# A change to a kernel

A Trainium2 kernel in raw Bass. Each change is traced through the code before it is run; then its result is given, and at the end why.

## The inputs

The reference program's inputs, by name, type and shape:

~~~text
x: float32 [8, 512, 256]
ctx_1024: float32 [8, 64, 256]
mask_Bx1x1xS2_ff0: float32 [8, 1, 1, 64]
L0_xattn_wq: float32 [256, 256]
L0_xattn_bq: float32 [256]
L0_xattn_wk: float32 [256, 256]
L0_xattn_bk: float32 [256]
L0_xattn_wv: float32 [256, 256]
L0_xattn_bv: float32 [256]
L0_xattn_wo: float32 [256, 256]
L0_xattn_bo: float32 [256]
L0_ffn_w_router: float32 [256]
L0_ffn_w_block: float32 [256, 256]
L1_xattn_Wq: float32 [256, 256]
L1_xattn_bq: float32 [256]
L1_xattn_Wk: float32 [256, 256]
L1_xattn_bk: float32 [256]
L1_xattn_Wv: float32 [256, 256]
L1_xattn_bv: float32 [256]
L1_xattn_Wo: float32 [256, 256]
L1_xattn_bo: float32 [256]
L1_ffn_gate_w: float32 [8, 256]
L1_ffn_gate_up_proj: float32 [8, 2048, 256]
L1_ffn_down_proj: float32 [8, 256, 1024]
~~~

## The kernel

This version passes the check below. Parts that the changes do not touch are left out, as marked.

~~~python
from contextlib import ExitStack
import numpy as np
import concourse.bass as bass
from concourse import mybir
P = 128
B, S, D = 8, 512, 256
SK = 64
H, DH = 16, 16
T = B * S
TJ = S // P
KD = D // P
HH = H // KD
QH = HH // 2
NPAIR = H // 2
PH = NPAIR // 2
GP = 2
NG = NPAIR // GP
KEEP = int(S * 0.75)
E, F = 8, 1024
FC = F // P
TOPK = 2
TT = 256
MINT = 2
PAD = TT
CAP = T + MINT * TT
NTMAX = T * TOPK // TT + MINT * E
ROW = D + E + 1
NEG = -1.0e9
EPS = 1e-5
SCALE = float(DH) ** -0.5
C_ID = 0
C_TRI = C_ID + P
C_BD = C_TRI + P
C_HALF = C_BD + QH
C_TRI8 = C_HALF + 2
C_BASE = C_TRI8 + (E + 1) * E
C_N = C_BASE + E
def build(nc, x_in, ctxT_in, maskr_in, maskc_in, w_in, bcol_in, bv_in, bo_in, wb_in, wr_in, gate_in, gu_in, dn_in,
          const_in, sel_in, tok_in, pad_in, zero_in, out):
    f32, f32r, bf16, i32 = mybir.dt.float32, mybir.dt.float32r, mybir.dt.bfloat16, mybir.dt.int32
    ALU, ACT, AX = mybir.AluOpType, mybir.ActivationFunctionType, mybir.AxisListType
    slots = nc.dram_tensor("slots", [E * CAP, ROW], f32).ap()
# ... lines 43 to 45 left out
    def sb(name, shape, dt, c=None):
        return (c or ctx).enter_context(nc.sbuf_tensor(name, shape, dt))
    def sem(name):
        return ctx.enter_context(nc.semaphore(name))
    def asf(ap):
        return ap.bitcast(f32)
    with ctx:
        bank = [ctx.enter_context(nc.psum_tensor(f"bank{i}", [P, 512], f32)) for i in range(8)]
# ... lines 54 to 62 left out
        with att:
# ... lines 64 to 133 left out
            with ExitStack() as cx:
                chi = a("chi", [P, KD * B * 2 * SK], f32r, cx)
                clo = a("clo", [P, KD * B * 2 * SK], f32r, cx)
            xh = a("xh", [P, KD, S], f32r)
            xl = a("xl", [P, KD, S], f32r)
            qq = [a(f"qq{p}", [P, KD, 2, S], f32r) for p in range(2)]
            g = type("Sems", (), {k: sem(k) for k in (
                "x0_in x_in const_in w0_in w1_in w2_in pool_ready setup v_ready mask_ready c_hi w_hi "
                "w_lo kv_ps k_hi k_lo v_done bn stats ln_act rstd_act newton rstd xn_ready x2_ready "
                "xT_ps xT_hi xT_lo x2T_ps x2T_hi x2T_lo q_ps q_hi q_lo s_ps max_done max_twice mT_ps m_hi m_lo "
                "st_ps exp_done pv_ps rec_done ctx_f cT_ps ctx_hi ctx_lo o_ps x_bo x_new kb_in kblk passed_v passed_a "
                "passed_p ones f_ps gelu srow_ps srow sc_ps score cmp cnt_ps keep_ok x_skip1 x_skip ffn_x lg_ps lg_sb exps "
                "sel_b pos_ps slot_read slot_ok xrow_ok rows_left scattered0 scattered1 x_out bounds_ok route counts "
# ... lines 147 to 150 left out
                def loop(n0, layer, side):
                    with eng.Fori(0, 2) as i:
                        for par in range(2):
                            step(i * 2 + (n0 + par), par, layer, layer, layer, side, side)
# ... lines 155 to 164 left out
            def tiles(n, layer, j=0, w=TJ):
                return ds(n * TJ + (j - layer * B * TJ), w)
            def xt(n, layer, j):
                return x[:, tiles(n, layer, j, 1), :].rearrange("p o d -> p (o d)")
            LO, HI = slice(0, P // 2), slice(P // 2, P)
            QUARTERS = ((LO, 0, LO, HI), (HI, 1, HI, LO))
            def layer_of(side):
                return 0 if side == "ffn" else 1
            def pad_slots(eng, half):
                eng.wait_ge(g.bounds_ok, 1)
                with eng.Fori(0, E // 2) as e:
                    r = eng.value_load(bounds[0:1, ds(e * 2 + (E + 1 + half), 1)], min_val=0, max_val=E * CAP - PAD)
                    eng.dma_start(slots[ds(r, PAD), :], pad_in[0:PAD, :]).then_inc(g.pads, 16)
# ... lines 178 to 183 left out
                                 x_in[b * S:(b + 1) * S, :].rearrange("(t p) d -> p t d", p=P)).then_inc(g.x0_in, 16)
                sp.dma_start(wraw[1][:], w_in[1]).then_inc(g.w2_in, 16)
                sp.dma_start(wbraw[:], wb_in).then_inc(g.w1_in, 16)
                sp.dma_start(wrraw[:], wr_in).then_inc(g.w1_in, 16)
                sp.dma_start(bo[:], bo_in).then_inc(g.w1_in, 16)
                sp.dma_start(gt[:], gate_in).then_inc(g.w1_in, 16)
                sp.dma_start(tokid[:], tok_in).then_inc(g.w1_in, 16)
                for b in range(2, B):
                    sp.dma_start(x[:, b * TJ:(b + 1) * TJ, :],
                                 x_in[b * S:(b + 1) * S, :].rearrange("(t p) d -> p t d", p=P)).then_inc(g.x_in, 16)
                sp.dma_start(out[T:T + MINT * TT, :], zero_in).then_inc(g.x_out, 16)
                with sp.Fori(0, E) as e:
                    sp.dma_start(slots[ds(e * CAP + PAD, (MINT - 1) * TT), :], pad_in[PAD:MINT * TT, :]).then_inc(g.padded, 16)
                def keys_in(n, par):
                    sp.wait_ge(g.kblk, n + 1)
                    for q, src in enumerate((LO, HI)):
                        for dst in (LO, HI):
                            sp.dma_start(asf(kb[par][dst, :, :, q, :]), asf(kt[src, :, :, :])).then_inc(g.kb_in, 16)
                def x_to_out(n):
                    sp.wait_ge(g.x_new, n * 2 + 3)
                    sp.dma_start(out[ds(n * S - B * S, S), :].rearrange("(t p) d -> p t d", p=P),
                                 x[:, tiles(n, 1), :]).then_inc(g.x_out, 16)
                keys_in(0, 0)
                def step(n, par, cur, nxt, nn, side, prev):
                    if nxt is not None:
                        keys_in(n + 1, 1 - par)
                    if side == "moe":
                        x_to_out(n - 1)
                    if side == "moe" and prev == "ffn":
                        sp.wait_ge(g.o_ps, 2 * B)
                        sp.dma_start(graw[:], gu_in[0]).then_inc(g.graw_in, 16)
                        sp.dma_start(draw[:], dn_in[0]).then_inc(g.graw_in, 16)
                pipeline(sp, step)
                x_to_out(NB2 - 1)
                pad_slots(sp, 0)
                sp.wait_ge(g.x_out, (B + 1) * 16)
            @block.gpsimd
            def _(pool):
                pool.memset(mm[:].bitcast(i32), 0)
                pool.memset(mkr[:].bitcast(i32), 0)
                pool.memset(mx[:], 0.0)
                pool.memset(oneb[:], 1.0)
                pool.memset(epst[:], EPS).then_inc(g.pool_ready, 1)
                def keys(n, par, layer):
                    if isinstance(n, int) and n == 0:
                        pool.wait_ge(g.k_lo, 2 * KD)
                        pool.wait_ge(g.v_done, 2 * B)
                        pool.wait_ge(g.const_in, 96)
                    else:
                        pool.wait_ge(g.mT_ps, n)
                        pool.wait_ge(g.kb_in, n * 64)
                        pool.sem_inc(g.passed_p, 1)
                    if isinstance(n, int) and n < 2:
                        pool.tensor_copy(vb[par][:, :, :, DH:DH + 1], const[:, C_HALF:C_HALF + 2].unsqueeze(1).unsqueeze(3).to_broadcast([P, NPAIR, 2, 1]))
                    for part in range(2):
                        for c in range(KD):
                            pool.tensor_tensor(
                                kt[:, part, c, :].rearrange("p (h k) -> p h k", h=QH),
                                asf(k_lay[layer][part][:, c, ds(n * SK - layer * B * SK, SK)]).unsqueeze(1).to_broadcast([P, QH, SK]),
                                const[:, C_BD:C_BD + QH].unsqueeze(2).to_broadcast([P, QH, SK]), ALU.mult)
                    if layer:
                        pool.tensor_copy(mkb[par][:], mkc[:, ds(n - B, 1)])
                    pool.tensor_tensor(vb[par][:, :, :, 0:DH],
                                       v_lay[layer][:, ds(n - layer * B, 1), :, :].rearrange("p o a d -> p (o a) d").unsqueeze(2).to_broadcast([P, NPAIR, 2, DH]),
                                       const[:, C_HALF:C_HALF + 2].unsqueeze(1).unsqueeze(3).to_broadcast([P, NPAIR, 2, DH]),
                                       ALU.mult).then_inc(g.kblk, 1)
                def update(m, par):
                    xb, n2 = x[:, tiles(m, 0), :], x2[par][:, :, 0:D]
                    pool.wait_ge(g.keep_ok, m + 1)
                    pool.wait_ge(g.gelu, m * 2 + 2)
                    pool.tensor_tensor(n2, n2, keep[:, 1, :].unsqueeze(2).to_broadcast([P, TJ, D]), ALU.mult).then_inc(g.x_skip1, 1)
                    pool.tensor_tensor(gl[:], gl[:], keep[:, 0, :].unsqueeze(2).to_broadcast([P, TJ, D]), ALU.mult).then_inc(g.x_skip1, 1)
                    pool.wait_ge(g.x_skip1, m * 2 + 1)
                    pool.sem_inc(g.passed_p, 1)
                    pool.tensor_tensor(xb, xb, n2, ALU.add).then_inc(g.x_skip, 1)
                    pool.wait_ge(g.x_skip, m + 1)
                    pool.sem_inc(g.passed_p, 1)
                    pool.tensor_tensor(xb, xb, gl[:], ALU.add).then_inc(g.ffn_x, 1)
                def add_bo(n, layer):
                    pool.wait_ge(g.xn_ready, n + 1)
                    xb = x[:, tiles(n, layer), :]
                    pool.sem_inc(g.passed_p, 1)
                    pool.tensor_tensor(xb, xb, bo[:, layer, :].unsqueeze(1).to_broadcast([P, TJ, D]), ALU.add).then_inc(g.x_bo, 1)
                def scatter(m, par):
                    pool.wait_ge(g.slot_ok, m - (B - 1))
                    pool.wait_ge(g.xrow_ok, m - (B - 1))
                    pool.sem_inc(g.passed_p, 1)
                    for kk in range(TOPK):
                        for j in range(TJ):
                            pool.indirect_dma_start(slots, bass.IndirectOffsetOnAxis(ap=si[par][:, kk, j:j + 1], axis=0),
                                                    x2[par][:, j, :], None).then_inc(scattered[par], 16)
                    pool.wait_ge(scattered[par], (m - (B + par)) * (TOPK * TJ * 8) + TOPK * TJ * 16)
                    pool.sem_inc(g.rows_left, 1)
# ... lines 277 to 282 left out
                def step(n, par, cur, nxt, nn, side, prev):
                    if nxt is not None:
                        keys(n + 1, 1 - par, nxt)
                    if prev == "ffn":
                        update(n - 2, par)
                    if prev == "moe":
                        pool.wait_ge(g.padded, E * 16)
                        scatter(n - 2, par)
                    if nn is not None:
                        add_bo(n + 2, nn)
# ... lines 293 to 296 left out
            def _(act):
# ... lines 298 to 305 left out
                def rstd(c, t):
                    act.wait_ge(g.stats, c + 1)
                    act.activation(rs[:, 0, t], mv[:, t, 1], ACT.Ln, bias=epst[:, 0:1]).then_inc(g.ln_act, 1)
                    act.wait_ge(g.ln_act, c + 1)
                    act.activation(rs[:, 1, t], rs[:, 0, t], ACT.Exp, scale=-0.5).then_inc(g.rstd_act, 1)
                def normed(n, c, layer, t0=0):
                    act.wait_ge(g.rstd, c + 1)
                    act.sem_inc(g.passed_a, 1)
                    for j in range(TJ):
                        ins = act.activation(xn[:, j, :], xt(n, layer, j), ACT.Identity, bias=rs[:, 4, t0 + j:t0 + j + 1],
                                             scale=rs[:, 3, t0 + j:t0 + j + 1])
                    ins.then_inc(g.xn_ready, 1)
                def normed2(m, par, side, c, first):
                    act.wait_ge(g.rstd, c + 1)
                    if side == "moe":
                        act.wait_ge(g.rows_left, m - (B - 1))
                        act.wait_ge(g.x_skip, B - 1 if first else B)
                    elif not first:
                        act.wait_ge(g.x_skip, m - 1)
                    act.sem_inc(g.passed_a, 1)
                    for j in range(TJ):
                        t = slice(TJ + j, TJ + j + 1)
                        ins = act.activation(x2[par][:, j, 0:D], xt(m, layer_of(side), j), ACT.Identity, bias=rs[:, 4, t], scale=rs[:, 3, t])
                    ins.then_inc(g.x2_ready, 1)
                def xT(n):
                    for c in range(KD):
                        act.wait_ge(g.xT_ps, n * KD + (c + 1))
                        act.activation(xh[:, c, :], bank[c][:], ACT.Copy).then_inc(g.xT_hi, 1)
                def x2T_hi(m, side):
                    if side == "moe":
                        act.wait_ge(g.ffn_x, B)
                    for c in range(KD):
                        act.wait_ge(g.x2T_ps, m * KD + (c + 1))
                        act.activation(xh[:, c, :] if side == "ffn" else x2T[:, c, :], bank[4 + c][:], ACT.Copy).then_inc(g.x2T_hi, 1)
                def q_hi(n, par, layer):
                    for c in range(KD):
                        act.wait_ge(g.q_ps, n * KD + (c + 1))
                        for rows, q, hi, lo in QUARTERS:
                            ins = act.activation(qq[par][hi, c, q, :], bank[c][rows, :], ACT.Identity, bias=bcol[rows, layer, 0, c:c + 1])
                        ins.then_inc(g.q_hi, 1)
                def m_hi(n):
                    act.wait_ge(g.mT_ps, n + 1)
                    act.activation(mm[0:64, :], bank[2][0:64, :], ACT.Copy, scale=-1.0).then_inc(g.m_hi, 1)
                def exps(n, par, layer, pairs):
                    for p in pairs:
                        act.wait_ge(g.st_ps, n * NPAIR + (p + 1))
                        act.activation(pr[:, p, :], bank[4 + p % 2][:], ACT.Exp, scale=SCALE,
                                       bias=mkb[par][:, 0:1] if layer else 0.0).then_inc(g.exp_done, 1)
                def ctx_hi(n):
                    for c in range(KD):
                        act.wait_ge(g.cT_ps, n * KD + (c + 1))
                        act.activation(ch[:, c, :], bank[6 + c][:], ACT.Copy).then_inc(g.ctx_hi, 1)
                def gelu(m, first):
                    if not first:
                        act.wait_ge(g.ffn_x, m)
                    for i, u in enumerate((1, 0)):
                        act.wait_ge(g.f_ps, m * 2 + (i + 1))
                        act.activation(gl[:, 2 * u:2 * u + 2, :].rearrange("p t d -> p (t d)"), bank[2 + u][:],
                                       ACT.Gelu_apprx_tanh).then_inc(g.gelu, 1)
                    act.preload_act_table_set("natural_log_exp_and_others")
                def srow_copy(m):
                    act.wait_ge(g.srow_ps, m + 1)
                    act.activation(srow[:], bank[2][:], ACT.Copy).then_inc(g.srow, 1)
                def ex_(m):
                    act.wait_ge(g.lg_sb, m - (B - 1))
                    act.activation(ex[:], es[:], ACT.Exp).then_inc(g.exps, 1)
                act.wait_ge(g.w0_in, 48)
                act.activation(chi[:], craw[:], ACT.Copy).then_inc(g.c_hi, 1)
                act.activation(w_lay[0][0][:], wraw[0][:], ACT.Copy).then_inc(g.w_hi, 1)
                act.wait_ge(g.w2_in, 16)
                act.activation(w_lay[1][0][:], wraw[1][:], ACT.Copy).then_inc(g.w_hi, 1)
                act.wait_ge(g.pool_ready, 1)
                rstd(0, slice(0, 2 * TJ))
                normed(0, 0, 0)
                for layer in range(2):
                    if layer:
                        act.wait_ge(g.const_in, 96)
                        act.activation(sel[:], selraw[:], ACT.Copy)
                        act.wait_ge(g.w1_in, 80)
                        act.activation(wrh[:], wrraw[:], ACT.Copy)
                        act.activation(wbh[:], wbraw[:], ACT.Copy).then_inc(g.wb_hi, 1)
                    for c in range(KD):
                        act.wait_ge(g.kv_ps, layer * (KD + B) + c + 1)
                        act.activation(k_lay[layer][0][:, c, :], bank[c][:], ACT.Identity,
                                       bias=bcol[:, layer, 1, c:c + 1]).then_inc(g.k_hi, 1)
                xT(0)
                normed(1, 0, 0, TJ)
                q_hi(0, 0, 0)
                m_hi(0)
                act.sem_inc(g.exp_done, 2)
                act.wait_ge(g.mask_ready, 1)
                def step(n, par, cur, nxt, nn, side, prev):
                    exps(n, par, cur, (0, 1))
                    if nxt is not None:
                        xT(n + 1)
                    exps(n, par, cur, (2, 3))
                    rstd(n + 1, slice(0 if nn is not None else TJ, 2 * TJ if side else TJ))
                    if nxt is not None:
                        q_hi(n + 1, 1 - par, nxt)
                    if prev == "moe":
                        ex_(n - 2)
                    exps(n, par, cur, (4, 5))
                    exps(n, par, cur, (6, 7))
                    if side:
                        normed2(n - 1, 1 - par, side, n + 1, prev != side or isinstance(n, int) and n == 2)
                    if nn is not None:
                        normed(n + 2, n + 1, nn)
                    if side:
                        x2T_hi(n - 1, side)
                    ctx_hi(n)
                    if nxt is not None:
                        m_hi(n + 1)
                    elif side == "moe":
                        ex_(n - 1)
                    if side == "ffn":
                        srow_copy(n - 1)
                        gelu(n - 1, prev is None)
                pipeline(act, step)
                rstd(NB2 + 1, slice(TJ, 2 * TJ))
                normed2(NB2 - 1, 1, "moe", NB2 + 1, False)
                x2T_hi(NB2 - 1, "moe")
                ex_(NB2 - 1)
                pad_slots(act, 1)
            @block.tensor
            def _(pe):
                def three(o, ahi, alo, bhi, blo):
                    n = len(ahi)
                    for c in range(n):
                        pe.matmul(o, ahi[c], bhi[c], start=c == 0, stop=False)
                        pe.matmul(o, ahi[c], blo[c], start=False, stop=False)
                        ins = pe.matmul(o, alo[c], bhi[c], start=False, stop=c == n - 1)
                    return ins
                def chunks(t, *rest):
                    return [t[(slice(None), k) + rest] for k in range(KD)]
                def wts(layer, i, cols=slice(None)):
                    return [[w_lay[layer][p][:, i, k, cols] for k in range(KD)] for p in range(2)]
                def transposes(src, b0, done):
                    for c in range(KD):
                        for j in range(TJ):
                            ins = pe.transpose(bank[b0 + c][:, j * P:(j + 1) * P], src[:, j, c * P:(c + 1) * P], ident[:])
                        ins.then_inc(done, 1)
                def tr(n):
                    pe.wait_ge(g.xn_ready, n + 1)
                    transposes(xn, 0, g.xT_ps)
                def tr2(m, par):
                    pe.wait_ge(g.x2_ready, m + 1)
                    transposes(x2[par], 4, g.x2T_ps)
                def q_proj(n, layer):
                    pe.wait_ge(g.xT_lo, n * KD + KD)
                    for c in range(KD):
                        wh, wl = wts(layer, 0, slice(c * P, (c + 1) * P))
                        three(bank[c][:], wh, wl, chunks(xh), chunks(xl)).then_inc(g.q_ps, 1)
                def maxima(n, par, layer, units):
                    for u in units:
                        j, c = u // KD, u % KD
                        pe.wait_ge(g.max_done, n * TJ * KD + (u + 1))
                        if layer:
                            pe.matmul(bank[2 + c][:], mrow, mkr[:, ds(n * SK - B * SK, SK)].unsqueeze(1).to_broadcast([P, HH, SK]),
                                      start=True, stop=False)
                        for q in range(2):
                            ins = pe.matmul(bank[2 + c][:, q * QH * SK:(q + 1) * QH * SK], qq[par][:, c, q, j * P:(j + 1) * P],
                                            kb[par][:, 0, c, q, :], start=not layer, stop=not layer or q == 1)
                        ins.then_inc(g.s_ps, 1)
                def maxima_T(n):
                    pe.wait_ge(g.max_twice, n + 1)
                    for j in range(TJ):
                        ins = pe.transpose(bank[2][:, j * P:(j + 1) * P], mx[:, j:j + 2, :].rearrange("p a b -> p (a b)"), ident[:])
                    ins.then_inc(g.mT_ps, 1)
                def scores(n, par, pairs):
                    for p in pairs:
                        c, q, o = p // PH, p % PH // 2, p % 2 * P
                        pe.wait_ge(g.exp_done, n * NPAIR + (p + 1))
                        for part in range(2):
                            pe.matmul(bank[4 + p % 2][:], kb[par][:, part, c, q, o:o + P], qq[par][:, c, q, :], start=part == 0, stop=False)
                    if pairs[0] == 0:
                        pe.wait_ge(g.m_lo, n + 1)
                    for p in pairs:
                        pe.matmul(bank[4 + p % 2][:], sel[:, p * P:(p + 1) * P], mm[:], start=False, stop=True).then_inc(g.st_ps, 1)
                def values(n, par, i):
                    pe.wait_ge(g.exp_done, n * NPAIR + (GP * (i + 1) + 2))
                    if i >= 2:
                        pe.wait_ge(g.ctx_f, n * NG + (i - 1))
                    W = 2 * (DH + 1)
                    for t in range(TJ):
                        for j in range(GP):
                            p = i * GP + j
                            ins = pe.matmul(bank[6 + i % 2][:, (t * GP + j) * W:(t * GP + j + 1) * W], pr[:, p, t * P:(t + 1) * P],
                                            vb[par][:, p, :, :], start=True, stop=True)
                    ins.then_inc(g.pv_ps, 1)
                def ctx_T(n):
                    pe.wait_ge(g.ctx_f, n * NG + NG)
                    transposes(cf, 6, g.cT_ps)
                def out_proj(n, layer):
                    pe.wait_ge(g.ctx_lo, n * KD + KD)
                    wh, wl = wts(layer, 3)
                    for u in range(2):
                        for t in range(2):
                            j = slice((2 * u + t) * P, (2 * u + t + 1) * P)
                            ins = three(bank[u][:, t * D:(t + 1) * D], chunks(ch, j), chunks(cl, j), wh, wl)
                        ins.then_inc(g.o_ps, 1)
                def ffn_mm(m):
                    for u in (1, 0):
                        if u == 0:
                            pe.wait_ge(g.srow, m + 1)
                        for t in range(2):
                            j = slice((2 * u + t) * P, (2 * u + t + 1) * P)
                            ins = three(bank[2 + u][:, t * D:(t + 1) * D], chunks(xh, j), chunks(xl, j), chunks(wbh), chunks(wbl))
                        ins.then_inc(g.f_ps, 1)
                def router(m):
                    pe.wait_ge(g.x2T_lo, m * KD + KD)
                    three(bank[2][:], chunks(wrh), chunks(wrl), chunks(xh), chunks(xl)).then_inc(g.srow_ps, 1)
                def router_T(m):
                    pe.wait_ge(g.srow, m + 1)
                    for j in range(TJ):
                        ins = pe.transpose(bank[6][:, j * P:(j + 1) * P], srow[:, j * P:(j + 1) * P], ident[:])
                    ins.then_inc(g.sc_ps, 1)
                def count(m):
                    pe.wait_ge(g.gelu, m * 2 + 2)
                    pe.wait_ge(g.cmp, m * 2 + 2)
                    for i in range(TJ):
                        for j in range(TJ):
                            pe.matmul(bank[3][:, i:i + 1], cmp1[:, j, i * P:(i + 1) * P], oneb[:, 0:1], start=j == 0, stop=False)
                        ins = pe.matmul(bank[3][:, i:i + 1], cmp2[:, i, :], oneb[:, 0:1], start=False, stop=True)
                    ins.then_inc(g.cnt_ps, 1)
                def gates(m):
                    pe.wait_ge(g.x2T_hi, m * KD + KD)
                    for j in range(TJ):
                        for k in range(KD):
                            ins = pe.matmul(bank[2][:, j * E:(j + 1) * E], x2T[:, k, j * P:(j + 1) * P], gt[:, k, :],
                                            start=k == 0, stop=k == KD - 1)
                    ins.then_inc(g.lg_ps, 1)
                def positions(m):
                    pe.wait_ge(g.sel_b, m - (B - 1))
                    for j in range(TJ):
                        for i in range(j):
                            pe.matmul(bank[3][:, j * E:(j + 1) * E], oneb[:], pickb[:, i, :], start=i == 0, stop=False)
                        pe.matmul(bank[3][:, j * E:(j + 1) * E], trib[:], pickb[:, j, :], start=j == 0, stop=True)
                    for i in range(TJ):
                        ins = pe.matmul(bank[3][:, TJ * E:(TJ + 1) * E], oneb[:], pickb[:, i, :], start=i == 0, stop=i == TJ - 1)
                    ins.then_inc(g.pos_ps, 1)
                for layer in range(2):
                    pe.wait_ge(g.w_lo, layer + 1)
                    if layer:
                        pe.wait_ge(g.k_lo, KD)
                    cview = lambda t: [t[:, k * B * 2 * SK:(k + 1) * B * 2 * SK].rearrange("p (b r s) -> p b r s", r=2, s=SK)[:, :, 0, :] for k in range(KD)]
                    for c in range(KD):
                        wh, wl = wts(layer, 1, slice(c * P, (c + 1) * P))
                        three(bank[c][:], wh, wl, cview(chi), cview(clo)).then_inc(g.kv_ps, 1)
                    wh, wl = wts(layer, 2)
                    for b in range(B):
                        if layer or b >= 4:
                            pe.wait_ge(g.v_done, layer * B + b - 3)
                        dup = lambda t: [t[:, (k * B + b) * 2 * SK:(k * B + b + 1) * 2 * SK] for k in range(KD)]
                        three(bank[4 + b % 4][:, 0:D], dup(chi), dup(clo), wh, wl).then_inc(g.kv_ps, 1)
                pe.wait_ge(g.k_lo, 2 * KD)
                tr(0)
                q_proj(0, 0)
                pe.wait_ge(g.q_lo, KD)
                pe.wait_ge(g.kblk, 1)
                pe.wait_ge(g.kb_in, 64)
                maxima(0, 0, 0, range(TJ * KD))
                maxima_T(0)
                pe.wait_ge(g.v_done, 2 * B)
                def step(n, par, cur, nxt, nn, side, prev):
                    pe.wait_ge(g.q_lo, n * KD + KD)
                    scores(n, par, (0, 1))
                    pe.wait_ge(g.x_new, n * 2 + 1)
                    if nxt is not None:
                        tr(n + 1)
                    scores(n, par, (2, 3))
                    if prev == "ffn":
                        pe.wait_ge(g.score, n - 1)
                    values(n, par, 0)
                    if prev == "moe" and nn is None:
                        positions(n - 2)
                    if nxt is not None:
                        q_proj(n + 1, nxt)
                    scores(n, par, (4, 5))
                    values(n, par, 1)
                    if prev == "ffn":
                        count(n - 2)
                    if prev == "moe" and nn is not None:
                        positions(n - 2)
                    scores(n, par, (6, 7))
                    if nxt is not None:
                        pe.wait_ge(g.q_lo, (n + 1) * KD + KD)
                        pe.wait_ge(g.kblk, n + 2)
                        pe.wait_ge(g.kb_in, n * 64 + 128)
                        if prev == "ffn":
                            pe.wait_ge(g.keep_ok, n - 1)
                        if prev == "moe":
                            pe.wait_ge(g.slot_read, n - B - 1)
                        maxima(n + 1, 1 - par, nxt, (0, 1))
                    values(n, par, 2)
                    if nxt is not None:
                        maxima(n + 1, 1 - par, nxt, (2, 3))
                    values(n, par, 3)
                    if nxt is not None:
                        maxima(n + 1, 1 - par, nxt, (4, 5))
                    if side:
                        tr2(n - 1, 1 - par)
                    if nxt is not None:
                        maxima(n + 1, 1 - par, nxt, (6, 7))
                    if side == "moe" and nxt is None:
                        gates(n - 1)
                    ctx_T(n)
                    if nxt is not None:
                        maxima_T(n + 1)
                        pe.wait_ge(g.q_lo, (n + 1) * KD + KD)
                    if side == "moe" and nxt is None:
                        positions(n - 1)
                    out_proj(n, cur)
                    if side and nxt is not None:
                        pe.wait_ge(g.m_lo, n + 2)
                    if side == "ffn":
                        router(n - 1)
                        ffn_mm(n - 1)
                        router_T(n - 1)
                    if side == "moe" and nxt is not None:
                        gates(n - 1)
                pipeline(pe, step)
                tr2(NB2 - 1, 1)
                gates(NB2 - 1)
                pe.wait_ge(g.slot_read, B - 1)
                positions(NB2 - 1)
            @block.vector
            def _(v):
                tri8 = const[:, C_TRI8:C_TRI8 + E * E].rearrange("p (e f) -> p e f", f=E)
                NROUTE = 13
                def stats(c, groups):
                    for n, layer, t0 in groups:
                        for j in range(TJ):
                            ins = v.bn_stats(st[:, t0 + j, :], xt(n, layer, j))
                    ins.then_inc(g.bn, 1)
                    v.wait_ge(g.bn, c + 1)
                    v.sem_inc(g.passed_v, 1)
                    for _, _, t0 in groups:
                        for j in range(TJ):
                            ins = v.bn_aggr(mv[:, t0 + j, :], st[:, t0 + j, :])
                    ins.then_inc(g.stats, 1)
                def newton(c, t):
                    v.wait_ge(g.rstd_act, c + 1)
                    v.tensor_tensor(rs[:, 2, t], rs[:, 1, t], rs[:, 1, t], ALU.mult).then_inc(g.newton, 1)
                    v.wait_ge(g.newton, c * 4 + 1)
                    v.scalar_tensor_tensor(rs[:, 2, t], mv[:, t, 1], EPS, rs[:, 2, t], ALU.add, ALU.mult).then_inc(g.newton, 1)
                    v.wait_ge(g.newton, c * 4 + 2)
                    v.tensor_scalar(rs[:, 2, t], rs[:, 2, t], -0.5, 1.5, ALU.mult, ALU.add).then_inc(g.newton, 1)
                    v.wait_ge(g.newton, c * 4 + 3)
                    v.tensor_tensor(rs[:, 3, t], rs[:, 1, t], rs[:, 2, t], ALU.mult).then_inc(g.newton, 1)
                    v.wait_ge(g.newton, c * 4 + 4)
                    v.scalar_tensor_tensor(rs[:, 4, t], mv[:, t, 0], -1.0, rs[:, 3, t], ALU.mult, ALU.mult).then_inc(g.rstd, 1)
                def lo(b0, hi, low, src, i, done):
                    for c in range(KD):
                        v.wait_ge(src, i * KD + (c + 1))
                        v.tensor_tensor(low[:, c, :], bank[b0 + c][:], asf(hi[:, c, :]), ALU.subtract).then_inc(done, 1)
                def q_lo(n, par, layer):
                    for c in range(KD):
                        v.wait_ge(g.q_hi, n * KD + (c + 1))
                        for rows, q, hi, lo in QUARTERS:
                            ins = v.scalar_tensor_tensor(qq[par][lo, c, q, :], bank[c][rows, :], bcol[rows, layer, 0, c:c + 1],
                                                         asf(qq[par][hi, c, q, :]), ALU.add, ALU.subtract)
                        ins.then_inc(g.q_lo, 1)
                def maxes(n, units):
                    for u in units:
                        j, c = u // KD, u % KD
                        v.wait_ge(g.s_ps, n * TJ * KD + (u + 1))
                        v.tensor_reduce(mx[:, j, c * HH:(c + 1) * HH], bank[2 + c][:].rearrange("p (h k) -> p h k", k=SK),
                                        AX.X, ALU.max).then_inc(g.max_done, 1)
                def maxes_twice(n):
                    v.wait_ge(g.max_done, n * TJ * KD + (TJ * KD + 2))
                    v.tensor_copy(mx[:, 0:TJ, 32:32 + H], mx[:, 0:TJ, 0:H]).then_inc(g.max_twice, 1)
                def m_lo(n):
                    v.wait_ge(g.m_hi, n + 1)
                    v.scalar_tensor_tensor(mm[32:64, :], bank[2][32:64, :], -1.0, asf(mm[32:64, :]),
                                           ALU.mult, ALU.subtract).then_inc(g.m_lo, 1)
                def ctx_f(n, i):
                    v.wait_ge(g.pv_ps, n * NG + (i + 1))
                    o = bank[6 + i % 2][:, 0:TJ * GP * 2 * (DH + 1)].rearrange("p (t h c) -> p t h c", h=2 * GP, c=DH + 1)
                    v.reciprocal(rec[:, i % 2, :, :], o[:, :, :, DH]).then_inc(g.rec_done, 1)
                    v.wait_ge(g.rec_done, n * NG + (i + 1))
                    w = 2 * GP * DH
                    v.tensor_tensor(cf[:, :, i * w:(i + 1) * w].rearrange("p t (h c) -> p t h c", c=DH), o[:, :, :, 0:DH],
                                    rec[:, i % 2, :, :].unsqueeze(3).to_broadcast([P, TJ, 2 * GP, DH]), ALU.mult).then_inc(g.ctx_f, 1)
                def x_up(n, layer):
                    v.wait_ge(g.x_bo, n + 1)
                    for u in range(2):
                        v.wait_ge(g.o_ps, n * 2 + (u + 1))
                        xb = x[:, tiles(n, layer, 2 * u, 2), :]
                        v.tensor_tensor(xb, bank[u][:].rearrange("p (t d) -> p t d", t=2), xb, ALU.add).then_inc(g.x_new, 1)
                def score(m):
                    v.wait_ge(g.sc_ps, m + 1)
                    v.tensor_copy(sc[:], bank[6][:].rearrange("p (t c) -> p t c", c=P)[:, :, 0:1]).then_inc(g.score, 1)
                def compare(m, js):
                    v.wait_ge(g.score, m + 1)
                    for j in js:
                        w = (j + 1) * P
                        v.tensor_scalar(cmp1[:, j, 0:w], srow[:, 0:w], sc[:, j, :], None, ALU.is_lt)
                        if j < TJ - 1:
                            v.tensor_scalar(cmp1[:, j, w:S], srow[:, w:S], sc[:, j, :], None, ALU.is_le)
                        ins = v.scalar_tensor_tensor(cmp2[:, j, :], srow[:, w - P:w], sc[:, j, :],
                                                     const[:, C_TRI:C_TRI + P], ALU.is_equal, ALU.mult)
                    ins.then_inc(g.cmp, 1)
                def keeps(m):
                    v.wait_ge(g.cnt_ps, m + 1)
                    v.tensor_scalar(keep[:, 0, :], bank[3][:, 0:TJ], float(KEEP), None, ALU.is_lt)
                    v.tensor_scalar(keep[:, 1, :], bank[3][:, 0:TJ], float(KEEP), None, ALU.is_ge).then_inc(g.keep_ok, 1)
                def dep(ins, m, i):
                    ins.then_inc(g.route, 1)
                    v.wait_ge(g.route, m * NROUTE + (i - B * NROUTE))
# ... lines 715 to 722 left out
                    dep(v.tensor_tensor(r2[:], lf, le, ALU.is_equal), m, 3)
                    dep(v.tensor_tensor(r2[:], r2[:], tri8.unsqueeze(1).to_broadcast([P, TJ, E, E]), ALU.mult), m, 4)
                    dep(v.tensor_tensor(r1[:], r1[:], r2[:], ALU.add), m, 5)
                    dep(v.tensor_reduce(rank[:], r1[:], AX.X, ALU.add), m, 6)
                    v.tensor_scalar(pickb[:], rank[:], float(TOPK), None, ALU.is_lt).then_inc(g.sel_b, 1)
                    dep(v.tensor_scalar(pick[:], rank[:], float(TOPK), None, ALU.is_lt), m, 7)
                def weights(m, par):
                    v.wait_ge(g.exps, m - (B - 1))
                    dep(v.tensor_tensor(es[:], ex[:], pick[:], ALU.mult), m, 11)
                    dep(v.tensor_reduce(sm[:, 0, :], es[:], AX.X, ALU.add), m, 12)
                    dep(v.reciprocal(sm[:, 1, :], sm[:, 0, :]), m, 13)
                    v.tensor_tensor(x2[par][:, :, D:D + E], es[:], sm[:, 1, :].unsqueeze(2).to_broadcast([P, TJ, E]), ALU.mult)
                    v.tensor_copy(x2[par][:, :, D + E].bitcast(i32), tokid[:, tiles(m, 1)]).then_inc(g.xrow_ok, 1)
                def slots_of(m, par):
                    v.wait_ge(g.pos_ps, m - (B - 1))
                    dep(v.tensor_tensor(slot[:], bank[3][:, 0:TJ * E].rearrange("p (t e) -> p t e", e=E),
                                        run[:].unsqueeze(1).to_broadcast([P, TJ, E]), ALU.add), m, 8)
                    v.tensor_tensor(run[:], run[:], bank[3][:, TJ * E:(TJ + 1) * E], ALU.add).then_inc(g.slot_read, 1)
                    for kk in range(TOPK):
                        ins = v.scalar_tensor_tensor(s2[:, kk, :, :], rank[:], float(kk), slot[:], ALU.is_equal, ALU.mult)
                    dep(ins, m, 9)
                    dep(v.tensor_reduce(sf[:], s2[:], AX.X, ALU.add), m, 10)
                    v.tensor_copy(si[par][:], sf[:]).then_inc(g.slot_ok, 1)
                v.sem_inc(g.x_new, 1)
                v.sem_inc(g.max_done, 2)
                v.sem_inc(g.rows_left, 2)
                v.wait_ge(g.c_hi, 1)
                v.tensor_tensor(clo[:], craw[:], asf(chi[:]), ALU.subtract)
                v.wait_ge(g.w_hi, 1)
                v.tensor_tensor(w_lay[0][1][:], wraw[0][:], asf(w_lay[0][0][:]), ALU.subtract).then_inc(g.w_lo, 1)
                v.wait_ge(g.x0_in, 32)
                stats(0, [(0, 0, 0), (1, 0, TJ)])
                v.wait_ge(g.pool_ready, 1)
                newton(0, slice(0, 2 * TJ))
                v.wait_ge(g.const_in, 96)
                v.tensor_copy(ident[:], const[:, C_ID:C_ID + P])
                v.tensor_copy(trib[:], const[:, C_TRI:C_TRI + P])
                v.tensor_copy(run[:], const[:, C_BASE:C_BASE + E]).then_inc(g.v_ready, 1)
                v.wait_ge(g.w_hi, 2)
                v.tensor_tensor(w_lay[1][1][:], wraw[1][:], asf(w_lay[1][0][:]), ALU.subtract).then_inc(g.w_lo, 1)
                for layer in range(2):
                    for c in range(KD):
                        v.wait_ge(g.k_hi, layer * KD + c + 1)
                        v.scalar_tensor_tensor(k_lay[layer][1][:, c, :], bank[c][:], bcol[:, layer, 1, c:c + 1],
                                               asf(k_lay[layer][0][:, c, :]), ALU.add, ALU.subtract).then_inc(g.k_lo, 1)
                    for b in range(B):
                        v.wait_ge(g.kv_ps, layer * (KD + B) + KD + b + 1)
                        for r in range(2):
                            q, hd = slice(r * SK, (r + 1) * SK), slice(r * DH, (r + 1) * DH)
                            ins = v.tensor_tensor(v_lay[layer][q, b, :, :],
                                                  bank[4 + b % 4][q, 0:D].rearrange("p (n c) -> p n c", c=2 * DH)[:, :, hd],
                                                  bv[q, layer, :].rearrange("p (n c) -> p n c", c=2 * DH)[:, :, hd], ALU.add)
                        ins.then_inc(g.v_done, 1)
                lo(0, xh, xl, g.xT_hi, 0, g.xT_lo)
                q_lo(0, 0, 0)
                v.wait_ge(g.w1_in, 80)
                for r in (0, 32):
                    v.tensor_scalar(mraw[r:r + 1, :], mraw[r:r + 1, :], NEG, 1.0 / SCALE, ALU.mult, ALU.mult)
                v.tensor_scalar(mkc[:], mkc[:], NEG, None, ALU.mult).then_inc(g.setup, 1)
                v.wait_ge(g.setup, 1)
                for r in (0, 32):
                    last = v.tensor_copy(mkr[r:r + 1, :], mraw[r:r + 1, :])
                last.then_inc(g.setup, 1)
                v.wait_ge(g.setup, 2)
                v.tensor_tensor(mkr[32:33, :], mraw[32:33, :], asf(mkr[32:33, :]), ALU.subtract).then_inc(g.mask_ready, 1)
                maxes(0, range(TJ * KD))
                maxes_twice(0)
                m_lo(0)
                v.wait_ge(g.x_in, (B - 2) * 16)
                def step(n, par, cur, nxt, nn, side, prev):
                    if side:
                        v.wait_ge(g.x_new, n * 2 + 1)
                    stats(n + 1, ([(n + 2, nn, 0)] if nn is not None else []) + ([(n - 1, layer_of(side), TJ)] if side else []))
                    if prev == "ffn":
                        score(n - 2)
                        compare(n - 2, (0, 1))
                    if prev == "moe" and nn is None:
                        gating(n - 2, par)
                    if nxt is not None:
                        lo(0, xh, xl, g.xT_hi, n + 1, g.xT_lo)
                    newton(n + 1, slice(0 if nn is not None else TJ, 2 * TJ if side else TJ))
                    ctx_f(n, 0)
                    if prev == "ffn":
                        compare(n - 2, (2, 3))
                    if prev == "moe" and nn is not None:
                        gating(n - 2, par)
                    elif prev == "moe":
                        slots_of(n - 2, par)
                    if nxt is not None:
                        q_lo(n + 1, 1 - par, nxt)
                    ctx_f(n, 1)
                    if prev == "ffn":
                        keeps(n - 2)
                    if prev == "moe":
                        if nn is not None:
                            slots_of(n - 2, par)
                        weights(n - 2, par)
                    if nxt is not None:
                        maxes(n + 1, (0, 1))
                    ctx_f(n, 2)
                    if nxt is not None:
                        maxes(n + 1, (2, 3))
                    ctx_f(n, 3)
                    if nxt is not None:
                        maxes(n + 1, (4, 5, 6, 7))
                        maxes_twice(n + 1)
                    if side == "moe" and nxt is None:
                        gating(n - 1, 1 - par)
                    lo(6, ch, cl, g.ctx_hi, n, g.ctx_lo)
                    if side == "moe" and nxt is None:
                        slots_of(n - 1, 1 - par)
# ... lines 834 to 836 left out
                    if side == "ffn":
                        lo(4, xh, xl, g.x2T_hi, n - 1, g.x2T_lo)
                    x_up(n, cur)
                pipeline(v, step)
# ... lines 841 to 847 left out
                def dep1(ins):
                    t[0] += 1
                    ins.then_inc(g.counts, 1)
                    v.wait_ge(g.counts, t[0])
# ... lines 852 to 866 left out
def moe(nc, sb, sem, bank, ident, bounds, graw, draw, graw_in, scattered, pads, slots, gu_in, dn_in, out):
    f32, f32r, i32 = mybir.dt.float32, mybir.dt.float32r, mybir.dt.int32
    ALU, ACT = mybir.AluOpType, mybir.ActivationFunctionType
    ds = bass.ds
    SJ = TT // P
    SPLIT = (3, 5, 7)
    XT_AT = 5
    NB = 4
    with ExitStack() as m:
# ... lines 876 to 878 left out
        xs = a("xs", [P, SJ, ROW], f32)
        xh = a("mxh", [P, KD * TT], f32r)
        xl = a("mxl", [P, KD * TT], f32r)
        sg = [a(f"sg{i}", [P, TT], f32) for i in range(2)]
        hf = [a(f"hf{i}", [P, TT], f32) for i in range(4)]
# ... lines 884 to 889 left out
        g = type("Sems", (), {k: sem("e_" + k) for k in (
            "w_in w_hi w_lo x_in x_read xT_ps xT_hi xT_lo gu_ps silu h_f h_hi h_lo y_ps y_ok meta wt_ok added y_free passed").split()})
        block = m.enter_context(nc.Block())
        def inner(w, c):
            return w[:].rearrange("p k (s f) -> p (k s) f", s=2)[:, :, c * P:(c + 1) * P]
        def experts(eng, tile):
            def expert(e, par, more):
                lo = eng.value_load(bounds[0:1, ds(e, 1)], min_val=0, max_val=NTMAX - MINT)
                hi = eng.value_load(bounds[0:1, ds(e + 1, 1)], min_val=MINT, max_val=NTMAX)
                tile(lo, e, lo, par, more)
                with eng.Fori(lo + 1, hi) as t:
                    tile(t, e, lo, par, False)
            with eng.Fori(0, E // 2 - 1) as e2:
                expert(e2 * 2, 0, True)
                expert(e2 * 2 + 1, 1, True)
            expert(E - 2, 0, True)
            expert(E - 1, 1, False)
        @block.sync
        def _(sp):
            for s in scattered:
                sp.wait_ge(s, B // 2 * TOPK * TJ * 16)
            sp.wait_ge(pads, E * 16)
            def tile(t, e, lo, par, more):
                sp.wait_ge(g.x_read, t + 1)
                row = nc.s_assert_within(e * CAP + (t - lo) * TT, 0, E * CAP - TT,
                                         skip_runtime_bounds_check_because="an expert has at most CAP / TT tiles")
                sp.dma_start(xs[:], slots[ds(row, TT), :].rearrange("(s p) r -> p s r", p=P)).then_inc(g.x_in, 16)
# ... lines 917 to 933 left out
        def _(act):
            def piece(c, par):
                act.activation(inner(gw[par][0], c), inner(graw, c), ACT.Copy)
                act.activation(dw[par][0][:, c, :], draw[:, c, :], ACT.Copy).then_inc(g.w_hi, 1)
            def load(e):
                act.dma_start(graw[:], gu_in[ds(e, 1)].rearrange("o p k f -> p (o k) f")).then_inc(g.w_in, 16)
                act.dma_start(draw[:], dn_in[ds(e, 1)].rearrange("o p k f -> p (o k) f")).then_inc(g.w_in, 16)
            def xT(t):
                act.wait_ge(g.xT_ps, t + 1)
                act.activation(xh[:], bank[0][:], ACT.Copy).then_inc(g.xT_hi, 1)
            def silu(t, f):
                act.wait_ge(g.gu_ps, t * FC + (f + 1))
                act.activation(sg[f % 2][:], bank[2 + f % NB][:, 0:TT], ACT.Silu).then_inc(g.silu, 1)
            def h_hi(t, f):
                act.wait_ge(g.h_f, t * FC + (f + 1 + NB))
                act.activation(hh[:, f, :], hf[f % 4][:], ACT.Copy).then_inc(g.h_hi, 1)
            def tile(t, e, lo, par, more):
                for f in range(FC):
                    silu(t, f)
# ... lines 953 to 976 left out
        def _(pe):
            def tr(t):
                pe.wait_ge(g.x_in, t * 16 + 16)
                for k in range(KD):
                    for s in range(SJ):
                        ins = pe.transpose(bank[0][:, k * TT + s * P:k * TT + (s + 1) * P], xs[:, s, k * P:(k + 1) * P], ident[:])
                ins.then_inc(g.xT_ps, 1)
            def tile(t, e, lo, par, more):
                (gh, gl), (dh, dl) = gw[par], dw[par]
                pe.wait_ge(g.xT_lo, t + 1)
                for f in range(FC):
                    if t is lo:
                        pe.wait_ge(g.w_lo, e * FC + (f + 1))
                    pe.wait_ge(g.h_f, t * FC + (f + 1))
                    for side in range(2):
                        c = slice(side * F + f * P, side * F + (f + 1) * P)
                        o = bank[2 + f % NB][:, side * TT:(side + 1) * TT]
                        for k in range(KD):
                            kx = slice(k * TT, (k + 1) * TT)
                            pe.matmul(o, gh[:, k, c], xh[:, kx], start=k == 0, stop=False)
                            pe.matmul(o, gh[:, k, c], xl[:, kx], start=False, stop=False)
                            ins = pe.matmul(o, gl[:, k, c], xh[:, kx], start=False, stop=k == KD - 1)
                    ins.then_inc(g.gu_ps, 1)
                tr(t + 1)
                pe.wait_ge(g.y_ok, t + 1)
                for s in range(SJ):
# ... lines 1003 to 1010 left out
                ins.then_inc(g.y_ps, 1)
            tr(0)
            experts(pe, tile)
        @block.vector
        def _(v):
# ... lines 1016 to 1018 left out
            def piece(n, c, par):
                v.wait_ge(g.w_hi, n + (c + 1))
                v.tensor_tensor(inner(gw[par][1], c), inner(graw, c), inner(gw[par][0], c).bitcast(f32), ALU.subtract)
                v.tensor_tensor(dw[par][1][:, c, :], draw[:, c, :], dw[par][0][:, c, :].bitcast(f32), ALU.subtract).then_inc(g.w_lo, 1)
            def xT(t):
                v.wait_ge(g.xT_hi, t + 1)
                v.tensor_tensor(xl[:], bank[0][:], xh[:].bitcast(f32), ALU.subtract).then_inc(g.xT_lo, 1)
                v.tensor_copy(meta[0][:], xs[:, :, D:ROW]).then_inc(g.x_read, 1)
            def h_f(t, f):
                v.wait_ge(g.silu, t * FC + (f + 1))
                v.tensor_tensor(hf[f % 4][:], bank[2 + f % NB][:, TT:2 * TT], sg[f % 2][:], ALU.mult).then_inc(g.h_f, 1)
            def h_lo(t, f):
                v.wait_ge(g.h_hi, t * FC + (f + 1))
                v.tensor_tensor(hl[:, f, :], hf[f % 4][:], hh[:, f, :].bitcast(f32), ALU.subtract).then_inc(g.h_lo, 1)
            def tile(t, e, lo, par, more):
                v.wait_ge(g.x_read, t + 2)
                v.tensor_copy(meta[1][:], meta[0][:]).then_inc(g.meta, 1)
# ... lines 1036 to 1080 left out
def kernel(**inputs):
# ... lines 1082 to 1084 left out
    def rows(w):
        return np.ascontiguousarray(w.reshape(-1, P, w.shape[-1]).transpose(1, 0, 2))
# ... lines 1087 to 1103 left out
    aps = {k: nc.dram_tensor(k, list(v.shape), mybir.dt.from_np(v.dtype), kind="ExternalInput").ap() for k, v in arrays.items()}
    aps["out"] = nc.dram_tensor("out", [T + MINT * TT, D], mybir.dt.float32, kind="ExternalOutput").ap()
# ... lines 1106 to 1109 left out
~~~

## The check

Each version is built for the chip and then run in the instruction-level simulator with its race detector on. The run must end, and the outputs must be finite and agree with the reference within bounds. A version can fail by a data race, a semaphore race, a deadlock, NaN or inf, wrong values, a read of memory that it has not written, or a refusal by the build. The simulator fills memory that was never written with NaN and refuses most reads of bytes that still belong to an earlier tile.

## Change 1, to the kernel above

~~~diff
--- before.py
+++ after.py
@@ -226,8 +226,8 @@
                 pool.memset(epst[:], EPS).then_inc(g.pool_ready, 1)
                 def keys(n, par, layer):
                     if isinstance(n, int) and n == 0:
-                        pool.wait_ge(g.k_lo, 2 * KD)
-                        pool.wait_ge(g.v_done, 2 * B)
+                        pool.wait_ge(g.k_lo, KD)
+                        pool.wait_ge(g.v_done, B)
                         pool.wait_ge(g.const_in, 96)
                     else:
                         pool.wait_ge(g.mT_ps, n)
@@ -410,9 +410,9 @@
                         normed2(n - 1, 1 - par, side, n + 1, prev != side or isinstance(n, int) and n == 2)
                     if nn is not None:
                         normed(n + 2, n + 1, nn)
+                    ctx_hi(n)
                     if side:
                         x2T_hi(n - 1, side)
-                    ctx_hi(n)
                     if nxt is not None:
                         m_hi(n + 1)
                     elif side == "moe":
@@ -551,15 +551,16 @@
                     for c in range(KD):
                         wh, wl = wts(layer, 1, slice(c * P, (c + 1) * P))
                         three(bank[c][:], wh, wl, cview(chi), cview(clo)).then_inc(g.kv_ps, 1)
+                    if layer:
+                        pe.wait_ge(g.k_lo, 2 * KD)
+                        tr(0)
+                        q_proj(0, 0)
                     wh, wl = wts(layer, 2)
                     for b in range(B):
                         if layer or b >= 4:
                             pe.wait_ge(g.v_done, layer * B + b - 3)
                         dup = lambda t: [t[:, (k * B + b) * 2 * SK:(k * B + b + 1) * 2 * SK] for k in range(KD)]
                         three(bank[4 + b % 4][:, 0:D], dup(chi), dup(clo), wh, wl).then_inc(g.kv_ps, 1)
-                pe.wait_ge(g.k_lo, 2 * KD)
-                tr(0)
-                q_proj(0, 0)
                 pe.wait_ge(g.q_lo, KD)
                 pe.wait_ge(g.kblk, 1)
                 pe.wait_ge(g.kb_in, 64)
@@ -602,13 +603,13 @@
                     values(n, par, 3)
                     if nxt is not None:
                         maxima(n + 1, 1 - par, nxt, (4, 5))
+                    ctx_T(n)
+                    if nxt is not None:
+                        maxima(n + 1, 1 - par, nxt, (6, 7))
                     if side:
                         tr2(n - 1, 1 - par)
-                    if nxt is not None:
-                        maxima(n + 1, 1 - par, nxt, (6, 7))
                     if side == "moe" and nxt is None:
                         gates(n - 1)
-                    ctx_T(n)
                     if nxt is not None:
                         maxima_T(n + 1)
                         pe.wait_ge(g.q_lo, (n + 1) * KD + KD)
@@ -765,6 +766,9 @@
                         v.wait_ge(g.k_hi, layer * KD + c + 1)
                         v.scalar_tensor_tensor(k_lay[layer][1][:, c, :], bank[c][:], bcol[:, layer, 1, c:c + 1],
                                                asf(k_lay[layer][0][:, c, :]), ALU.add, ALU.subtract).then_inc(g.k_lo, 1)
+                    if layer:
+                        lo(0, xh, xl, g.xT_hi, 0, g.xT_lo)
+                        q_lo(0, 0, 0)
                     for b in range(B):
                         v.wait_ge(g.kv_ps, layer * (KD + B) + KD + b + 1)
                         for r in range(2):
@@ -773,8 +777,6 @@
                                                   bank[4 + b % 4][q, 0:D].rearrange("p (n c) -> p n c", c=2 * DH)[:, :, hd],
                                                   bv[q, layer, :].rearrange("p (n c) -> p n c", c=2 * DH)[:, :, hd], ALU.add)
                         ins.then_inc(g.v_done, 1)
-                lo(0, xh, xl, g.xT_hi, 0, g.xT_lo)
-                q_lo(0, 0, 0)
                 v.wait_ge(g.w1_in, 80)
                 for r in (0, 32):
                     v.tensor_scalar(mraw[r:r + 1, :], mraw[r:r + 1, :], NEG, 1.0 / SCALE, ALU.mult, ALU.mult)
~~~

### Trace

1. The diff, hunk by hunk.
- `keys(0)` on the Pool queue waits for `k_lo >= KD` (2, was 4) and `v_done >= B` (8, was 16).
- Scalar `step`: `ctx_hi(n)` (banks 6 and 7, `ch`) moves ahead of `x2T_hi(n - 1, side)` (banks 4 and 5, `xh` or `x2T`).
- Tensor setup: `tr(0)` and `q_proj(0, 0)`, with the wait `k_lo >= 4`, move between layer 1's K projection and its V projection. Banks 0 and 1, `xn`, `xh`, `xl`; semaphores `xT_ps`, `q_ps`.
- Tensor `step`: `ctx_T(n)` moves ahead of `maxima(6, 7)` and `tr2`.
- Vector setup: `lo(0, ...)` and `q_lo(0, 0, 0)` move between layer 1's `k_lo` and its V evacuation. They write `xl` and `qq[0]`.

2. `keys(0)`. It reads `k_lay[0]`, `v_lay[0]` and const. In the Vector queue `k_lo` counts layer 0 as 1, 2 and layer 1 as 3, 4. `v_done` reaches 8 after layer 0's eighth evacuation. Both waits cover exactly the layer 0 data that is read. Could `kt`, `kb` or `vb` occupy bytes still read by layer 1 setup? Their allocations are left out, so this remains undecided.

3. Scalar order against Tensor order in `step`. Is there a cycle? Tensor now does `ctx_T(n)`, then `tr2`. Scalar now waits for `cT_ps`, then for `x2T_ps`. The orders agree. `ctx_T` waits for `ctx_f >= n*NG + NG`, which Vector gives in `ctx_f(n, 3)`, ahead of `maxes(4..7)`. `maxima(6, 7)` waits for `max_done` counts that Vector can give without any `ctx_hi`. With `nxt` None, `gates(n-1)` waits for `x2T_hi`. Scalar reaches that after `ctx_hi(n)`, whose `cT_ps` Tensor has already sent. Vector's `gating` then proceeds before `lo(6, ...)`. No cycle.

4. Banks in `step`. Banks 6 and 7 receive `ctx_T` after the last `ctx_f`, so the value reads are finished. Banks 4 and 5 receive `tr2` after `x2_ready`. Scalar gives that in `normed2`, later in its strict queue than `exps(n, par, cur, (6, 7))`. Is `ch` overwritten while `out_proj(n-1)` reads it? `cT_ps` for n is issued by Tensor after `out_proj(n-1)`, and the Trainium skill's TensorE page says MATMULs start and complete in program order. This closes.

5. Setup progress. Tensor waits for `k_lo >= 4`. Vector gives 3 and 4 after `k_hi`, which needs layer 1's K results and the loads behind `const_in` and `w1_in`, none of layer 1's V groups. `tr(0)` needs `xn_ready >= 1`, from `normed(0, 0, 0)` before Scalar's layer loop. Scalar finishes its loop after `k_hi` 4 and reaches `xT(0)`. Vector's `lo` takes `xT_hi` 1 and 2 and gives `xT_lo` 1 and 2, so `q_proj` runs and gives `q_ps`. Scalar does `normed(1, 0, 0, TJ)` and `q_hi(0, 0, 0)`. Vector's `q_lo` follows, then the V evacuations. Tensor's b = 0 wait for layer 1 is `v_done >= 8 + 0 - 3 = 5`, already met with 8. At b = 4 it is 9, given by the first layer 1 evacuation. No deadlock.

6. PSUM in setup. K of layer 1 used banks 0 and 1, and `k_lo >= 4` means Vector has read both. `tr(0)` then uses them, and `q_proj` waits for `xT_lo`, after both hi and lo reads. V uses banks 4 to 7. No bank is shared between the moved reads and V.

7. SBUF in setup. Do `xh`, `xl` and `qq[0]` have bytes of their own? The allocation reads `with ExitStack() as cx:`, containing `chi = a("chi", [P, KD * B * 2 * SK], f32r, cx)` and `clo`, then after the block `xh`, `xl`, `qq`. Leaving the block releases `chi` and `clo` before the latter are placed. Sizes per partition: `chi` is 2*8*2*64 = 2048 elements, 8192 bytes; `clo` likewise, 16384 in all. `xh` is 2*512*4 = 4096 bytes, `xl` 4096, `qq[0]` 2*2*2... corrected in the next step.

8. `qq[0]` is `[P, KD, 2, S]`: 2*2*512 = 2048 elements, 8192 bytes. With released space reused in order, `xh` and `xl` lie on `chi`, and `qq[0]` lies exactly on `clo`. The sum 4096 + 4096 + 8192 matches 16384 bytes. The body of `a` is left out, but the explicit scoped stack passed to it has this reuse as its effect.

9. Who still reads `chi` and `clo`? Layer 1's V loop: `dup(chi)` and `dup(clo)` in `three(bank[4 + b % 4][:, 0:D], dup(chi), dup(clo), wh, wl)`. Before the change `tr(0)` came after all sixteen V groups, so `xT_ps` ordered `xT(0)` and everything after it behind the last read. Now `xT_ps` comes first.

10. First trip of the new order. Scalar's `act.activation(xh[:, c, :], bank[c][:], ACT.Copy)` runs after `xT_ps` and overwrites the first half of `chi`; Vector's `xl` overwrites the second half. Tensor waits for `xT_lo >= 2` in `q_proj`, so its V reads of `chi` are ordered after those writes. They do not race, but obtain activations instead of the context. Layer 1's V would be wrong.

11. Then `clo`. Scalar's `q_hi` writes `qq[0]` after `q_ps` 1 and 2. Tensor issues `q_proj`, then immediately V for b = 0, whose only wait, `v_done >= 5`, was met in layer 0. Does anything hold b = 0..3 behind `q_hi` or `q_lo`? Waits of 5, 6, 7 and 8 are all met by layer 0. Does anything hold `q_hi` behind V? Its waits are `q_ps >= 1` and `>= 2`, both before V. `q_lo` waits only for `q_hi`. The reads of `dup(clo)` for b = 0..3 and the writes of `qq[0]` are therefore unordered. For k = 0, b = 0 reads elements 0..127, which are `qq[0][:, 0, 0, 0:128]`, written by c = 0 of `q_hi`. For b = 4 and later, `v_done >= 9` follows `q_lo` in Vector's queue, so those reads are ordered but stale in meaning.

12. Remaining place: `xn`. `normed(1, ...)` overwrites it after `xT(0)` waited for both `xT_ps`, so `tr(0)` has finished reading. Closed.

13. Ranking. The overlay of `qq[0]` on `clo` gives unordered Scalar and Vector writes against Tensor reads during setup. The overlay of `xh` and `xl` on `chi` gives ordered but wrong inputs, visible only in the final comparison. The race has no closing wait and is met first, so the forecast is a data race, with wrong values as the alternative.

Verdict before the run: it fails with a data race (chance of passing: 4 in 100).

### Result

The version read memory that it had not written, or went out of bounds.

~~~text
RuntimeError: Attempt to read data for sbuf tensor chi (id: 89) accessed memory that's potentially conflicting with
  - xh (line 47, 
~~~

## Trying a fix

Step 10, with the overlay of steps 7 and 8, names this read: the message's `chi` (id 89) now conflicts with `xh`, placed by line 47; the rest is cut. The moved `q_proj(0, 0)` forces that overwrite. Repair: order `xT(0)` and `q_proj` after V, which also closes step 11's `clo`.

~~~diff
--- before.py
+++ after.py
@@ -389,4 +389,5 @@
                         act.activation(k_lay[layer][0][:, c, :], bank[c][:], ACT.Identity,
                                        bias=bcol[:, layer, 1, c:c + 1]).then_inc(g.k_hi, 1)
+                act.wait_ge(g.kv_ps, 2 * (KD + B))
                 xT(0)
                 normed(1, 0, 0, TJ)
@@ -555,5 +556,4 @@
                         pe.wait_ge(g.k_lo, 2 * KD)
                         tr(0)
-                        q_proj(0, 0)
                     wh, wl = wts(layer, 2)
                     for b in range(B):
@@ -562,4 +562,5 @@
                         dup = lambda t: [t[:, (k * B + b) * 2 * SK:(k * B + b + 1) * 2 * SK] for k in range(KD)]
                         three(bank[4 + b % 4][:, 0:D], dup(chi), dup(clo), wh, wl).then_inc(g.kv_ps, 1)
+                q_proj(0, 0)
                 pe.wait_ge(g.q_lo, KD)
                 pe.wait_ge(g.kblk, 1)
@@ -767,7 +768,4 @@
                         v.scalar_tensor_tensor(k_lay[layer][1][:, c, :], bank[c][:], bcol[:, layer, 1, c:c + 1],
                                                asf(k_lay[layer][0][:, c, :]), ALU.add, ALU.subtract).then_inc(g.k_lo, 1)
-                    if layer:
-                        lo(0, xh, xl, g.xT_hi, 0, g.xT_lo)
-                        q_lo(0, 0, 0)
                     for b in range(B):
                         v.wait_ge(g.kv_ps, layer * (KD + B) + KD + b + 1)
@@ -778,4 +776,6 @@
                                                   bv[q, layer, :].rearrange("p (n c) -> p n c", c=2 * DH)[:, :, hd], ALU.add)
                         ins.then_inc(g.v_done, 1)
+                lo(0, xh, xl, g.xT_hi, 0, g.xT_lo)
+                q_lo(0, 0, 0)
                 v.wait_ge(g.w1_in, 80)
                 for r in (0, 32):
~~~

`kv_ps` reaches 2 * (2 + 8) = 20 at the last V group, so `xh` is written only after every read of `chi` and `clo`; `xl` and `qq[0]` follow through `xT_hi` and `q_ps`. `tr(0)` stays early, and Vector finishes all V evacuations before its `lo`, so no cycle appears. The remaining risk is the earlier `keys(0)`: `kt`, `kb` or `vb` may lie on setup bytes whose allocations are left out. Chance of passing: 82 in 100.

The patched version passed the check.

The pass confirms that with `xT(0)` behind `kv_ps` 20, which only the last V group gives, the refused read is gone; it was not run on a chip. The patch cures the fault. It gives up the early `q_proj(0, 0)`, `lo` and `q_lo`, and keeps `tr(0)` ahead of V and the other hunks. No hunk was tested alone. The forecast's remark on `kt`, `kb` and `vb` concerned left-out allocations.

## Why change 1 failed

The rule that decides the case comes from the check's text and the message: bytes that a later tensor has since written belong to it, and most reads of them under the old name are refused, this matmul's read of `chi` among them. Before the change, `tr(0)` came after the last V matmul, so `xT_ps`, and with it every write of `xh`, `xl` and `qq[0]`, followed the last read of `chi` and `clo`. A chip would be harmed too, since the code's own waits put activations where layer 1's V expects context.

The trace in hindsight. Steps 7 to 10 reached the cause; step 13 chose the wrong outcome. It called the `chi` overlay "ordered but wrong inputs, visible only in the final comparison". That was assumed: the check refuses most reads of bytes that belong to another tile.

Step 13 also ranked the race first. In `three`, the first V matmul is `pe.matmul(o, ahi[c], bhi[c], start=c == 0, stop=False)` with `ahi` from `dup(chi)`; `dup(clo)` enters only as `alo`, in the third. The `chi` fault lies behind `xT_lo` on every schedule, so in Tensor's program order it comes before the unordered `clo` reads against `qq[0]`.

That race, step 11, follows from the printed waits if `qq[0]` lies on `clo`, but the body of `a` is left out, the message shows only `chi` and `xh`, and the race was not run to a report. One detail there is too wide: by `QUARTERS`, `q_hi` writes `qq[0][:, 0, 0, :]` only on partitions 0 to 63, and `q_lo` writes the other half. The patched version lacks the race: `q_ps` now follows the last V matmul, and the Trainium skill's TensorE page gives in-order matmul completion. The byte counts and the `v_done` values of 5 and 9 hold on recount.

To carry over. When a producer moves ahead of a loop that reads tensors from a closed scope, list the later tensors that reuse their bytes. If waits force the new write before the old read, and the read is among the most that the check refuses, forecast a refused read of stale ownership, not a race.
